# A change to a kernel

A Trainium2 kernel in raw Bass. Each change is traced through the code before it is run; then its result is given, and at the end why.

## The inputs

From the reference program:

~~~python
kernel_name = 'mk_xattn_ffn_d2_seqx_r8_df4a0a'
~~~

The reference program's inputs, by name, type and shape:

~~~text
x: float32 [64, 64, 128]
ctx_768: float32 [64, 64, 96]
mask_BxS_bf1: bool [64, 64]
mask_BxS2_bf1: bool [64, 64]
L0_xattn_Wq: float32 [128, 128]
L0_xattn_Wk: float32 [96, 128]
L0_xattn_Wv: float32 [96, 128]
L0_xattn_W_film_in: float32 [128, 256]
L0_xattn_b_film_in: float32 [256]
L0_xattn_W_film_out: float32 [128, 256]
L0_xattn_b_film_out: float32 [256]
L0_xattn_g_norm_in: float32 [128]
L0_xattn_b_norm_in: float32 [128]
L0_xattn_g_norm_out: float32 [128]
L0_xattn_b_norm_out: float32 [128]
L0_xattn_g_ffn: float32 [128]
L0_xattn_b_ffn: float32 [128]
L0_xattn_W1: float32 [128, 512]
L0_xattn_b1: float32 [512]
L0_xattn_W2: float32 [512, 128]
L0_xattn_b2: float32 [128]
L0_xattn_log_dt: float32 [128]
L0_xattn_A_re: float32 [128, 64]
L0_xattn_A_im: float32 [128, 64]
L0_xattn_C_re: float32 [128, 64]
L0_xattn_C_im: float32 [128, 64]
L0_xattn_D_skip: float32 [128]
L0_xattn_mod_gate: float32 []
L0_ffn_rw1: float32 [128, 512]
L0_ffn_rb1: float32 [512]
L0_ffn_rw2: float32 [512, 8]
L0_ffn_rb2: float32 [8]
L0_ffn_ew1: float32 [8, 128, 512]
L0_ffn_eb1: float32 [8, 512]
L0_ffn_ew2: float32 [8, 512, 128]
L0_ffn_eb2: float32 [8, 128]
L1_xattn_Wq: float32 [128, 128]
L1_xattn_bq: float32 [128]
L1_xattn_Wk: float32 [96, 128]
L1_xattn_bk: float32 [128]
L1_xattn_Wv: float32 [96, 128]
L1_xattn_bv: float32 [128]
L1_xattn_Wo: float32 [128, 128]
L1_xattn_bo: float32 [128]
L1_xattn_scale: float32 [1]
L1_ffn_Wg: float32 [8, 128]
L1_ffn_W1: float32 [8, 256, 128]
L1_ffn_b1: float32 [8, 256]
L1_ffn_A1: float32 [8, 16, 128]
L1_ffn_B1: float32 [8, 256, 16]
L1_ffn_W2: float32 [8, 128, 256]
L1_ffn_b2: float32 [8, 128]
L1_ffn_A2: float32 [8, 16, 256]
L1_ffn_B2: float32 [8, 128, 16]
L1_ffn_W3: float32 [8, 256, 128]
L1_ffn_b3: float32 [8, 256]
L1_ffn_A3: float32 [8, 16, 128]
L1_ffn_B3: float32 [8, 256, 16]
~~~

## The kernel

This version passes the check below. Parts that the changes do not touch are left out, as marked.

~~~python
from contextlib import ExitStack
import numpy as np
import concourse.bass as bass
from concourse import mybir
F32 = mybir.dt.float32
U8 = mybir.dt.uint8
I32 = mybir.dt.int32
U32 = mybir.dt.uint32
F32R = mybir.dt.float32r
ALU = mybir.AluOpType
ACT = mybir.ActivationFunctionType
AX = mybir.AxisListType
P = 128
B, T, D = 64, 64, 128
# ... lines 15 to 25 left out
NS = 64
# ... lines 27 to 29 left out
HE = 256
R = 16
STILE = 256
NTILE = 2 * B * T // STILE + NE - 1
SROWS = (NE - 1) * B * T + NTILE * STILE
SPARE = 2 * B * T
ROW = D + 2
DE = D + NE
EPS = 1e-5
MASKED = -1e30
TAKEN = -3e38
TWO_PI = 2.0 * np.pi
ROUND = float(1.5 * 2 ** 23)
VEC = {}
for _name, _n in (("L0_xattn_b1", 4), ("L0_ffn_rb1", 4), ("L1_xattn_bq", 1), ("L1_xattn_bk", 1),
                  ("L1_xattn_bv", 1), ("L0_xattn_g_ffn", 1), ("L0_xattn_b_ffn", 1),
                  ("L0_ffn_eb1", 32),
                  ("L1_ffn_b1", 16), ("L1_ffn_b3", 16)):
    VEC[_name] = (sum(n for _, n in VEC.values()), _n)
NVEC = sum(n for _, n in VEC.values())
class Steps:
    def __init__(self, eng, sem):
        self.eng, self.sem, self.n = eng, sem, 0
    def did(self, ins):
        ins.then_inc(self.sem, 1)
        self.n += 1
    def wait(self):
        self.eng.wait_ge(self.sem, self.n)
    def then(self, ins):
        self.did(ins)
        self.wait()
    def passed(self):
        self.eng.sem_inc(self.sem, 1)
        self.n += 1
        self.wait()
    def clear(self):
        self.wait()
        self.eng.sem_clear(self.sem)
        self.n = 0
class Marks:
    def __init__(self, eng, sem):
        self.eng, self.sem, self.n = eng, sem, 0
    def did(self, ins):
        ins.then_inc(self.sem, 1)
        self.n += 1
        return self.n
    def wait(self, n):
        self.eng.wait_ge(self.sem, n)
class Chip:
    def __init__(self, nc, ctx):
        self.nc, self.ctx = nc, ctx
        self.own, self.before = [], []
    def sb(self, name, shape, dt=F32, ctx=None):
        return (ctx or self.ctx).enter_context(self.nc.sbuf_tensor(name, shape, dt))
    def ps(self, name, shape, ctx, dt=F32):
        return ctx.enter_context(self.nc.psum_tensor(name, shape, dt))
    def sem(self, name):
        self.own.append(self.nc.alloc_semaphore(name=name))
        return self.own[-1]
    def end_phase(self, by=None):
        for h in self.own:
            (by or self.nc.sync).sem_clear(h)
        for h in self.before:
            self.nc.release_semaphore(h)
        self.own, self.before = [], self.own
class Tile:
    def __init__(self, t, k, j, fixed):
        self.t, self.k, self.j, self.fixed = t, k, j, fixed
    def by(self, d):
        q = self.j + d
        return Tile(self.t + d, self.k + q // 2, q % 2, self.fixed)
    def real(self):
        return not self.fixed or 0 <= self.t < NT
def sweep(eng, slot, first, lo, hi, last):
    for t in range(first, lo):
        slot(Tile(t, t // 2, t % 2, True))
    with eng.Fori(0, (hi - lo) // 2) as i:
        for q in range(2):
            slot(Tile(i * 2 + (lo + q), i + (lo + q) // 2, (lo + q) % 2, False))
    for t in range(hi, last):
        slot(Tile(t, t // 2, t % 2, True))
def march(slot, first, last):
    for t in range(first, last):
        slot(Tile(t, t // 2, t % 2, True))
def after(eng, sem, n):
    if not isinstance(n, int) or n > 0:
        eng.wait_ge(sem, n)
def wide(ap, shape):
    return ap.to_broadcast(shape)
def block_statistics(dve, step, src, w):
    for k in range(TB):
        step.did(dve.bn_stats(w["st"][:, k, :], src[:, k, :]))
    step.wait()
    for k in range(TB):
        m = dve.bn_aggr(w["mv"][:, k, :], w["st"][:, k, :])
    return m
def inverse_root(pool, step, w, done):
    v, r = w["v"][:], w["rstd"][:]
    step.then(pool.tensor_scalar(v, w["mv"][:, :, 1], EPS, None, ALU.add))
    n = v.shape[1]
    pool.tensor_tensor(r, v, w["half"][:, 0:n], ALU.pow).then_inc(done, 1)
def normalise_block(dve, out, src, w):
    for k in range(TB):
        m = dve.tensor_scalar(out[:, k, :], src[:, k, :], w["mv"][:, k, 0:1], w["rstd"][:, k:k + 1], ALU.subtract, ALU.mult)
    return m
class Fold:
    NC = HE // P
    DEPTH = 2
    FACTORS = 13 * 16
    def __init__(self, C, A, G, ctx):
        self.A, self.G = A, G
# ... lines 141 to 151 left out
    def load_factors(self, sp, part):
        A, NC = self.A, self.NC
# ... lines 154 to 215 left out
class Kernel:
# ... lines 217 to 220 left out
        def units(at, n, pattern=None, **k):
# ... lines 222 to 246 left out
    def more(self, step, eng, z, a, factor, room):
        if a == 1:
            self.times(step, eng, self.one(z, 1), self.one(z, 0), factor, room)
        else:
            by = tuple(wide(q.unsqueeze(1), [P, a, NS]) for q in factor)
            self.times(step, eng, self.powers(z, a, a), self.powers(z, 0, a), by, room, a)
# ... lines 253 to 268 left out
def setup(nc, C, A, G):
    K = G.kernel
    with ExitStack() as ctx:
# ... lines 272 to 285 left out
        with nc.Block() as block:
            @block.sync
            def _(sp):
# ... lines 289 to 305 left out
                rows = A["ctx_768"].rearrange("b t d -> (b t) d")
                for t in range(AT_HAND):
                    sp.dma_start(G.ring[t][:], rows[t * P:(t + 1) * P, :]).then_inc(s["rest"], 16)
                sp.wait_ge(s["memory"], 2)
                own = G.dskip[:]
                pitch = own.ap[0][0]
                sp.dma_start(bass.AP(own.tensor, own.offset, [[8 * pitch, 16], [1, 8]]),
# ... lines 313 to 445 left out
def first_attention(nc, C, A, G):
    scale = 1.0 / float(np.sqrt(DH0).astype(np.float32))
    with ExitStack() as ctx:
# ... lines 449 to 455 left out
        rs, at, abd = two("rs", [P, 2, H0]), G.at0["at"], G.at0["abd"]
# ... lines 457 to 465 left out
        s = {n: C.sem("att0_" + n) for n in (
            "turned", "turned_sb", "qk", "qk_sb", "scores", "scores_kept", "scores_sb", "max", "diff", "exp",
            "attn", "attn_turned", "attn_sb", "u", "u_sb", "film", "film_sb", "mod",
            "ctx_kept", "weights", "dve", "pool", "toeplitz", "normal", "gated", "film_rows",
# ... lines 470 to 487 left out
        with nc.Block() as block:
            @block.sync
            def _(sp):
                def rows(t):
                    return ctx_v[bass.ds(t * P, P), :]
                def slot(x):
                    c = x.by(RING - 2)
                    if c.real() and c.t >= AT_HAND:
                        after(sp, s["u"], c.t - RING + 1)
                        sp.dma_start(cs[c.t % RING][:], rows(c.t)).then_inc(loaded[c.t % RING], 16)
# ... lines 498 to 523 left out
            def _(pool):
# ... lines 525 to 558 left out
                def slot(x):
                    j, a, c, m, n = x.j, x.by(3), x.by(-4), x.by(-1), x.by(1)
# ... lines 561 to 571 left out
                    if m.real():
                        pool.wait_ge(s["weights"], m.t + 1)
# ... lines 574 to 593 left out
            def _(pe):
# ... lines 595 to 623 left out
                def slot(x):
                    turn, qk, score, attn, vec, film = (x.by(d) for d in (3, 2, 1, -1, -2, -3))
# ... lines 626 to 665 left out
            def _(act):
# ... lines 667 to 694 left out
                def slot(x):
                    turn, qk, attn, vec, film, score, n = (x.by(d) for d in (3, 2, -1, -2, -3, 1, KEPT))
# ... lines 697 to 715 left out
                    if qk.real():
# ... lines 717 to 720 left out
                        for h in range(H0):
                            rows = slice(DH0 * h, DH0 * h + DH0)
                            m = copy(kb[j][rows, :, h, :], psa[j][rows, 384:512].rearrange("p (b g) -> p b g", b=2))
# ... lines 724 to 736 left out
            def _(dve):
# ... lines 738 to 744 left out
                own = Marks(dve, s["dve"])
                flat = lambda m: m[:].rearrange("p h g -> p (h g)")
                last = {}
                def top(x, r, src, ready):
                    marks = []
                    for h in range(H0):
                        if r > 0:
                            own.wait(ready[h])
# ... lines 753 to 755 left out
                        else:
                            marks.append(own.did(mx))
                    return marks
                def replace(x, r, src, h, found):
                    if r == 0 and h == H0 - 1:
                        dve.wait_ge(s["max"], x.t + 1)
                    else:
                        own.wait(found[h])
                    return own.did(dve.match_replace(wk_[x.j][:, h, :], m8[x.j][:, h, r, :], src[:, h, :], TAKEN))
                def slot(x):
                    t, j, p = x.t, x.j, x.by(-1)
                    if p.real():
                        dve.wait_ge(s["exp"], p.t + 1)
                        after(dve, s["attn"], p.t - 1)
                        own.wait(last[p.t])
                        masked = own.did(dve.scalar_tensor_tensor(flat(pr[p.j]), flat(wk_[p.j]), TAKEN / 3, flat(ee[p.j]),
# ... lines 772 to 775 left out
                    if p.real():
                        own.wait(masked)
                        summed = own.did(dve.tensor_reduce(rs[p.j][:, 0, :], pr[p.j][:], AX.X, ALU.add))
                    if x.real():
                        done = [replace(x, 0, sc[j], h, found) for h in range(2)]
                    if p.real():
                        own.wait(summed)
                        inverse = own.did(dve.reciprocal(rs[p.j][:, 1, :], rs[p.j][:, 0, :]))
                    if x.real():
                        done += [replace(x, 0, sc[j], h, found) for h in range(2, 3)]
                    if p.real():
                        own.wait(inverse)
                        if p.t == 0:
                            dve.wait_ge(s["side_kept"], made("mask"))
                        dve.tensor_tensor(rs[p.j][:, 1, :], rs[p.j][:, 1, :], wide(G.tmask[:, p.t:p.t + 1], [P, H0]), ALU.mult).then_inc(s["weights"], 1)
# ... lines 791 to 803 left out
def convolution(nc, C, A, G):
    CH = 16
    NG = D // CH
    with ExitStack() as ctx:
# ... lines 808 to 810 left out
        s = {n: C.sem("conv_" + n) for n in ("y", "y_film", "y_shift", "y_sum", "padded", "weights")}
        with nc.Block() as block:
            @block.sync
            def _(sp):
# ... lines 815 to 822 left out
                for dst, src in loads:
                    sp.dma_start(dst, src).then_inc(s["weights"], 16)
                sp.wait_ge(s["weights"], 16 * len(loads))
# ... lines 826 to 834 left out
            def _(pe):
                for g in range(NG):
                    after(pe, s["y_film"], g - 3)
                    for c in range(CH):
                        for b2 in range(2):
                            rows = slice(T * b2, T * b2 + T)
                            mm = pe.matmul(psy[g % 4][rows, c, :], G.toe[rows, g * CH + c, :], G.XM[rows, :, g * CH + c],
# ... lines 842 to 857 left out
def combine_rows(nc, C, G):
    with ExitStack() as ctx:
# ... lines 860 to 877 left out
        with nc.Block() as block:
# ... lines 879 to 998 left out
def first_mlp_and_router(nc, C, A, G):
# ... lines 1000 to 1002 left out
    with ExitStack() as ctx:
# ... lines 1004 to 1018 left out
        count_i, count = (C.sb("rt_count" + n, [P, P], dt=k, ctx=ctx) for n, k in (("_i", I32), ("", F32)))
# ... lines 1020 to 1036 left out
        s = {n: C.sem("mlp_" + n) for n in (
            "xs", "turned", "xf", "y", "y_taken", "biased", "xn", "turned1", "xf1", "logits", "logits_sb", "summed", "lg", "pick",
            "d", "exp", "sel", "pos", "dve", "pool", "counts", "zeros", "cleared", "rows",
# ... lines 1040 to 1059 left out
        with nc.Block() as block:
            @block.sync
            def _(sp):
# ... lines 1063 to 1071 left out
                rows = G.rows.rearrange("(p t) d -> p t d", p=P)
                for j in range(2):
                    expert_weights(sp, A, G, j, s["experts"])
                for b in range(NBLK):
                    sp.wait_ge(s["xn"], b + 1)
                    sp.dma_start(rows[:, b * TB:(b + 1) * TB, :], G.XT[:, b * TB:(b + 1) * TB, :]).then_inc(s["rows"], 16)
                sp.wait_ge(s["cleared"], 4 * 16)
                sp.wait_ge(s["rows"], NBLK * 16)
# ... lines 1080 to 1082 left out
            def _(pool):
# ... lines 1084 to 1095 left out
                for t in range(-2, NBLK + 1):
# ... lines 1097 to 1100 left out
                    if blk(t + 2):
                        rows = slice((t + 2) * TB, (t + 3) * TB)
                        pool.wait_ge(s["xs"], t + 3)
                        pool.tensor_tensor(G.XT[:, rows, :], G.XT[:, rows, :], wide(b2[:].unsqueeze(1), [P, TB, D]), ALU.add)
                        pool.tensor_tensor(G.X[:, rows, :], G.X[:, rows, :], wide(bout[:].unsqueeze(1), [P, TB, D]), ALU.add).then_inc(s["biased"], 1)
# ... lines 1106 to 1281 left out
                        step.then(TT(scores, mine["oh"][k], chosen, ALU.mult))
                        step.then(dve.tensor_reduce(slot[:, k * NT + first:k * NT + last], scores, AX.X, ALU.add))
                    slots, highs, lows = (m[:].rearrange("p (k t) -> p k t", k=2)[:, :, batch] for m in (slot, high, low))
                    step.then(TS(highs, slots, 1.0 / P, -64.5 / P, ALU.mult, ALU.add))
                    step.then(TS(highs, highs, ROUND, None, ALU.add))
                    step.then(TS(highs, highs, ROUND, None, ALU.subtract))
                    step.did(dve.scalar_tensor_tensor(lows, highs, -float(P), slots, ALU.mult, ALU.add))
                    mine = [slice(k * NT + first, k * NT + last) for k in range(2)]
                    for c in mine:
                        step.did(TT(column[:, c, :], wide(count[:, 0:NS2].unsqueeze(1), [P, n, NS2]), wide(high[:, c].unsqueeze(2), [P, n, NS2]),
                                    ALU.is_equal))
                    step.wait()
                    step.did(TS(lows, lows, -1.0, None, ALU.add))
                    for c in mine:
                        m = TT(given[:, c, :], column[:, c, :], wide(name[:, c].unsqueeze(2), [P, n, NS2]), ALU.mult)
                    m.then_inc(s["named"], 1)
                    step.wait()
                    for q, columns in row_parts(i):
                        a, k = columns.start, len(columns)
                        TT(row[q][:, a % QUARTER:a % QUARTER + k, :], wide(count[:].unsqueeze(1), [P, k, P]),
                           wide(low[:, a:a + k].unsqueeze(2), [P, k, P]), ALU.is_equal).then_inc(s["row"], 1)
                names = pstab
                dve.wait_ge(s["table"], 1)
                step.did(TS(second[:], names, float(B * T) + 0.5, None, ALU.is_gt))
                step.then(TS(vacant[:], names, 0.5, None, ALU.is_lt))
                step.did(dve.scalar_tensor_tensor(source[:], second[:], -float(B * T), names, ALU.mult, ALU.add))
                step.then(TT(home[:], vacant[:], spare[:], ALU.mult))
                step.did(TS(source[:], source[:], -1.0, 0.0, ALU.add, ALU.max))
                step.then(TT(home[:], home[:], names, ALU.add))
                step.did(dve.tensor_copy(G.source[:], source[:]))
                step.then(dve.tensor_copy(G.home[:], home[:]))
def expert_weights(sp, A, G, e, done):
    sp.dma_start(G.ew1[e % 2][:], A["L0_ffn_ew1"][e]).then_inc(done, 16)
    sp.dma_start(G.ew2[e % 2][:], A["L0_ffn_ew2"][e].rearrange("(c p) d -> p c d", p=P)).then_inc(done, 16)
def first_experts(nc, C, A, G):
    eb1 = VEC["L0_ffn_eb1"][0]
    S = CAP // P
    with ExitStack() as ctx:
        w1, w2 = G.ew1, G.ew2
        AHEAD = 4
        xr = [C.sb(f"ex_rows{j}", [P, S, D], ctx=ctx) for j in range(AHEAD)]
        xt = [C.sb(f"ex_turned{j}", [D, CAP], ctx=ctx) for j in range(2)]
        hs = [C.sb(f"ex_hs{j}", [P, 4, CAP], ctx=ctx) for j in range(2)]
        ys = [C.sb(f"ex_ys{j}", [P, S, D], ctx=ctx) for j in range(2)]
        b2 = C.sb("ex_b2", [1, NE, D], ctx=ctx)
        psh = [C.ps(f"ex_psh{c}", [P, CAP], ctx) for c in range(4)]
        pst = C.ps("ex_pst", [P, CAP], ctx)
        psy = [C.ps(f"ex_psy{j}", [P, S, D], ctx) for j in range(2)]
        s = {n: C.sem("ex_" + n) for n in ("turned", "turned_sb", "y", "y_sb", "b2", "later", "zero")}
        h_ps = [C.sem(f"ex_h_ps{c}") for c in range(4)]
        h_sb = [C.sem(f"ex_h_sb{c}") for c in range(4)]
# ... lines 1333 to 1339 stand in the diff
                for e in range(2, NE):
                    sp.wait_ge(s["y"], e - 1)
                    expert_weights(sp, A, G, e, loaded[e % 2])
                m = G.att
                later = [(m["w" + k][:, 0:D], A["L1_xattn_W" + k]) for k in "qkvo"]
                later += [(m["bo"][:], A["L1_xattn_bo"].partition_broadcast(P)), (m["scale"][:], A["L1_xattn_scale"].partition_broadcast(P))]
                later += [(G.moe["wg"][:], A["L1_ffn_Wg"])]
                later += [(G.moe["bd"][32 * k:32 * k + NE, k, :], A["L1_ffn_b2"]) for k in range(TB)]
                n13, n2 = 2 * HE, HE // P * D
                kept = G.folded.rearrange("e p w -> p e w")
                for m, n in enumerate("13"):
                    v = VEC["L1_ffn_b" + n][0]
                    later += [(kept[:, :, n13 + n2 + 2 * m:n13 + n2 + 2 * m + 2], G.vec[:, v:v + 2 * NE].rearrange("p (e c) -> p e c", e=NE))]
                sp.wait_ge(s["zero"], 1)
                for dst, src in later:
                    sp.dma_start(dst, src).then_inc(s["later"], 16)
                sp.wait_ge(s["later"], 16 * len(later))
            @block.gpsimd
            def _(pool):
                def fetch(e):
                    after(pool, s["turned"], e - AHEAD + 1)
                    for k in range(S):
                        pool.indirect_dma_start(xr[e % AHEAD][:, k, :], None, G.rows,
                                                bass.IndirectOffsetOnAxis(ap=G.source[:, S * e + k:S * e + k + 1], axis=0)
                                                ).then_inc(rows[e % AHEAD], 16)
                for e in range(AHEAD):
                    fetch(e)
                for e in range(NE):
                    j = e % 2
                    pool.wait_ge(s["y_sb"], e + 1)
                    for k in range(S):
                        pool.indirect_dma_start(G.planes, bass.IndirectOffsetOnAxis(ap=G.home[:, S * e + k:S * e + k + 1], axis=0),
                                                ys[j][:, k, :], None).then_inc(kept[j], 16)
                    if e + AHEAD < NE:
                        fetch(e + AHEAD)
                for j in range(2):
                    pool.wait_ge(kept[j], NE // 2 * S * 16)
            @block.tensor
            def _(pe):
                def turn(e):
                    pe.wait_ge(rows[e % AHEAD], (e // AHEAD + 1) * S * 16)
                    after(pe, s["turned_sb"], e)
                    for k in range(S):
                        mm = pe.transpose(pst[:, k * P:(k + 1) * P], xr[e % AHEAD][:, k, :], G.ident[:])
                    mm.then_inc(s["turned"], 1)
                turn(0)
                for e in range(NE):
                    j = e % 2
# ... lines 1388 to 1413 left out
            def _(dve):
                def keep_rows(e):
                    j = e % 2
                    dve.wait_ge(s["y"], e + 1)
                    after(dve, kept[j], e // 2 * S * 16)
# ... lines 1419 to 1423 left out
                    dve.tensor_copy(xt[e % 2][:], pst[:]).then_inc(s["turned_sb"], 1)
                    if e > 0:
                        keep_rows(e - 1)
                keep_rows(NE - 1)
def second_attention_and_router(nc, C, A, G):
    bqi, bki = (VEC["L1_xattn_" + n][0] for n in ("bq", "bk"))
    HG = 4
    NP = H1 // 2
    NB = 3
    with ExitStack() as ctx:
        def two(name, shape, dt=F32):
            return [C.sb(f"a1_{name}{j}", shape, dt, ctx=ctx) for j in range(2)]
        wq, wk, wv, wo, sca = (G.att[n] for n in ("wq", "wk", "wv", "wo", "scale"))
        gs, bd, cst, cols = (G.moe[n] for n in ("gs", "bd", "cst", "cols"))
        bqs, neg = (C.sb("a1_" + n, [P, 1], ctx=ctx) for n in ("bqs", "neg"))
        m4 = C.sb("a1_m4", [P, HG], ctx=ctx)
        bk4 = C.sb("a1_bk4", [P, HG], ctx=ctx)
        ones = C.sb("a1_ones", [P, 2, 2, 2, DH1], ctx=ctx)
        vb = two("vb", [P, 2 * NP * 32])
        qt, kr, kb = two("qt", [P, P]), two("kr", [P, P]), two("kb", [P, 2, HG, T])
        mx, dd, pp = two("mx", [P, H1]), two("dd", [P, H1, T]), two("pp", [P, H1, T])
        pt = two("pt", [P, NP, P])
        rt, of = two("rt", [P, P]), two("of", [P, P])
        rb = [C.sb(f"r2_rows{j}", [P, 2, TB, ROW], ctx=ctx) for j in range(NB)]
        full = {n: C.sb("r2_" + n, [P, NT] + k, ctx=ctx) for n, k in (
            ("st", [6]), ("mv", [2]), ("v", []), ("nm", []), ("rstd", []), ("shift", []), ("mc", [NE]), ("lg", [NE]), ("e", [NE]), ("idx", []),
            ("m0", []), ("m1", []), ("d", []), ("q", []), ("sel", [NE]), ("pos", [NE]))}
        gate = C.sb("r2_gate", [P, 2, NT], ctx=ctx)
        oh, prod = C.sb("r2_oh", [P, NBLK, 2, TB, NE], ctx=ctx), C.sb("r2_prod", [P, NBLK, 2, TB, NE], ctx=ctx)
        gx = [C.sb(f"r2_gx{k}", [P, NBLK, TB, NE], ctx=ctx) for k in range(2)]
        slotf, slot = (C.sb("r2_slot" + n, [P, NBLK, 2, TB], dt, ctx=ctx) for n, dt in (("f", F32), ("u", U32)))
        run = C.sb("r2_run", [P, NT + 1, NE], ctx=ctx)
        first = C.sb("r2_first", [P, NE], ctx=ctx)
        home_i = C.sb("r2_home", [P, 2, NT], I32, ctx=ctx)
        tile_i, tile_f = C.sb("r2_tile_i", [P, NTILE], I32, ctx=ctx), C.sb("r2_tile_f", [P, NTILE], ctx=ctx)
        n_t = [C.sb(f"r2_tiles{j}", [P, NE], ctx=ctx) for j in range(2)]
        past, begun = (C.sb("r2_" + n, [P, NTILE, NE - 1], ctx=ctx) for n in ("past", "begun"))
        exp_of, exp_at = (C.sb("r2_" + n, [P, NTILE], ctx=ctx) for n in ("of", "at"))
        gt = C.sb("r2_gt", [P, NBLK, P], ctx=ctx)
        psx = C.ps("a1_psx", [P, 512], ctx)
        pss = [C.ps(f"a1_pss{h}", [P, 2, 512], ctx) for h in range(2)]
        psp = [C.ps(f"a1_psp{h}", [P, 4, P], ctx) for h in range(2)]
        pso = C.ps("a1_pso", [P, 512], ctx)
        psr = pso[:, 448:448 + TB * NE]
        psn = psx[:, 0:NE]
        s = {n: C.sem("a1_" + n) for n in (
            "ready", "zero", "qkv", "based", "v_sb", "q_sb", "k_sb", "kb",
            "scores", "lowest", "centred", "exp", "turned", "turned_sb", "inverse", "o", "of", "y", "x", "pool")}
        r = {n: C.sem("r2_" + n) for n in (
            "iota", "lg", "var", "root", "rows", "d", "exp", "sel", "ranks", "pos", "counted",
            "slot", "gs", "gturned", "gt", "bias", "bias_sum", "dve")}
        sent = [C.sem(f"r2_sent{j}") for j in range(NB)]
        def vb_rows(j, odd):
            whole = vb[j][:]
            return bass.AP(whole.tensor, whole.offset + T * odd * whole.ap[0][0] + DH1 * odd,
                           [[whole.ap[0][0], T], [64, NP], [48, 2], [1, DH1]])
        def tiles(b):
            return slice(b * TB, (b + 1) * TB)
        def part(b):
            return {k: m[:, tiles(b)] for k, m in full.items()} | {"half": G.half}
        def due(x, lag):
            b, rest = divmod(x.t - lag - (TB - 1), TB)
            return b if rest == 0 and 0 <= b < NBLK else None
        def outcome(t):
            return pss[1][:, 0, :] if t == NT - 1 else pso
        def result(t):
            return {NT - 3: pss[0][:, 0, 0:DE], NT - 2: pss[0][:, 1, 0:DE], NT - 1: pss[0][:, 0, 0:DE]}.get(t, pso[:, 2 * P:2 * P + DE])
        def rank_place(b):
            return {LAST - 1: pss[1][:, 1, 0:TB * NE], LAST: psp[0][:, 0, 0:TB * NE]}.get(b, psr)
        def done(x, lag):
# ... lines 1494 to 1500 stand in the diff
                step.then(pool.memset(m4[:], 1.0))
                for g in range(4):
                    rows = m4[32 * g:32 * g + 32, :]
                    step.then(pool.affine_select(out=rows, in_=rows, compare_op=ALU.is_ge, fill=0.0,
                                                 base=0, pattern=[[-DH1, HG]], channel_multiplier=1))
                    step.then(pool.affine_select(out=rows, in_=rows, compare_op=ALU.is_ge, fill=0.0,
                                                 base=DH1 - 1, pattern=[[DH1, HG]], channel_multiplier=-1))
                pool.sem_inc(s["zero"], 1)
                for j in range(2):
                    step.then(pool.memset(vb[j][:], 0.0))
                step.then(pool.memset(ones[:], 0.0))
                for pair in range(2):
                    for odd in range(2):
                        step.then(pool.memset(ones[T * odd:T * odd + T, pair, pair, odd, :], 1.0))
                pool.sem_inc(s["zero"], 1)
                pool.iota(home_i[:], pattern=[[B * T, 2], [1, NT]], base=0, channel_multiplier=NT).then_inc(r["iota"], 1)
                pool.iota(tile_i[:], pattern=[[1, NTILE]], base=0, channel_multiplier=0).then_inc(r["iota"], 1)
                pool.wait_ge(s["ready"], 1)
                def root(b):
                    w = part(b)
                    pool.wait_ge(r["var"], b + 1)
                    step.did(pool.tensor_scalar(w["v"], w["mv"][:, :, 1], EPS, None, ALU.add))
                    step.then(pool.tensor_scalar(w["nm"], w["mv"][:, :, 0], -1.0, None, ALU.mult))
                    step.then(pool.tensor_tensor(w["rstd"], w["v"], w["half"][:, 0:TB], ALU.pow))
                    pool.tensor_tensor(w["shift"], w["nm"], w["rstd"], ALU.mult).then_inc(r["root"], 1)
                def add_constant(b):
                    rows = G.XE[:, tiles(b), :]
                    pool.tensor_tensor(rows, rows, wide(cst[:].unsqueeze(1), [P, TB, DE]), ALU.add).then_inc(s["based"], 1)
                def slot_of(x):
                    a = x.by(3)
                    if a.real():
                        pool.wait_ge(s["k_sb"], a.t + 1)
                        after(pool, s["scores"], 2 * (a.t - 1))
                        k = kr[a.j][:].rearrange("p (b k) -> p b k", b=2)
                        for h in range(HG):
                            m = pool.tensor_scalar(kb[a.j][:, :, h, :], k, m4[:, h:h + 1], bk4[:, h:h + 1], ALU.mult, ALU.add)
                            if h < HG - 1:
                                step.then(m)
                        m.then_inc(s["kb"], 1)
                        pool.wait_ge(s["kb"], a.t + 1)
                    if x.by(1).real() and (x.t + 1) % TB == 0:
                        add_constant((x.t + 1) // TB)
                    if due(x, 3) is not None:
                        root(due(x, 3))
                    b, t = divmod(x.t - PLACE - (TB - 1), TB)
                    if 0 <= b < NBLK:
                        if t == 0:
                            pool.wait_ge(r["rows"], b + 1)
                            pool.wait_ge(r["slot"], b + 1)
                        send(b, t)
                def send(b, t):
                    for k in range(2):
                        pool.indirect_dma_start(G.slots, bass.IndirectOffsetOnAxis(ap=slot[:, b, k, t:t + 1], axis=0),
                                                rb[b % NB][:, k, t, :], None).then_inc(sent[b % NB], 16)
# ... lines 1555 to 1557 left out
                for b in (LAST - 1, LAST):
                    pool.wait_ge(r["rows"], b + 1)
# ... lines 1560 to 1564 left out
                for j in range(NB):
                    pool.wait_ge(sent[j], 2 * TB * 16 * len(range(j, NBLK, NB)))
            @block.tensor
            def _(pe):
                def slot_of(x):
                    a, g, c, d = x.by(3), x.by(1), x.by(-1), x.by(-2)
                    if g.real():
# ... lines 1572 to 1574 left out
                        for half in range(2):
                            if half == 1:
                                after(pe, s["exp"], 2 * g.t)
                            for b in range(2):
                                for h in range(2):
                                    rows = slice(64 * half + 32 * h, 64 * half + 32 * h + 32)
                                    mm = pe.matmul(pss[half][T * b:T * b + T, h, 0:HG * T], qt[g.j][rows, T * b:T * b + T],
                                                   kb[g.j][rows, b, :, :], start=True, stop=True)
# ... lines 1583 to 1677 left out
            def _(act):
# ... lines 1679 to 1695 left out
                def keep_rows(b, k):
                    t = b * TB + k
                    act.activation(rb[b % NB][:, :, k, 0:D], wide(G.X[:, t:t + 1, :], [P, 2, D]), ident,
                                   scale=full["rstd"][:, t:t + 1], bias=full["shift"][:, t:t + 1])
                def slot_of(x):
                    a, g = x.by(3), x.by(1)
# ... lines 1702 to 1718 left out
                    if due(x, LG) is not None:
                        b = due(x, LG)
                        act.wait_ge(r["root"], b + 1)
                        after(act, sent[b % NB], 2 * TB * 16 * (b // NB))
# ... lines 1723 to 1731 left out
                def keep_places(b):
                    h = rb[b % NB][:, :, :, D:D + 1].bitcast(U32).rearrange("p k t a -> p k (t a)")
                    act.activation(h, home_i[:, :, tiles(b)], ACT.Copy).then_inc(r["rows"], 1)
# ... lines 1735 to 1745 left out
                for b in (LAST - 1, LAST):
                    act.wait_ge(r["root"], b + 1)
                    after(act, sent[b % NB], 2 * TB * 16 * (b // NB))
# ... lines 1749 to 1758 left out
            def _(dve):
# ... lines 1760 to 1801 left out
                def place(b):
# ... lines 1803 to 1811 left out
                    dve.wait_ge(r["rows"], b + 1)
                    dve.tensor_copy(rb[b % NB][:, :, :, D + 1:D + 2].rearrange("p k t a -> p k (t a)"), gate[:, :, tiles(b)]).then_inc(r["slot"], 1)
# ... lines 1814 to 1833 left out
                def slot_of(x):
                    g, c, d, n = x.by(1), x.by(-1), x.by(-2), x.by(-3)
# ... lines 1836 to 1910 left out
                centre_logits(LAST - 1)
                dve.wait_ge(r["lg"], LAST)
                choose_first(LAST - 1)
                choose_second(LAST - 1)
                add_result(t1)
                normalise(t2)
                place_ranks(LAST - 1)
                place(LAST - 1)
                normalise(t3)
                add_result(t2)
                for n in (t0, t1, t2):
                    statistics(n)
                add_result(t3)
                statistics(t3)
                step.wait()
                for n in (t0, t1, t2, t3):
                    m = dve.bn_aggr(full["mv"][:, n.t, :], full["st"][:, n.t, :])
                m.then_inc(r["var"], 1)
                means(LAST)
                centre_logits(LAST)
                dve.wait_ge(r["lg"], LAST + 1)
                choose_first(LAST)
                choose_second(LAST)
                place_ranks(LAST)
                place(LAST)
                gates(0)
                gates(1)
                table()
                for b in range(NBLK):
                    dve.wait_ge(r["bias"], b + 1)
                    rows = G.X[:, tiles(b), :]
                    TT(rows, rows, pss[b // 2 % 2][:, b % 2, :].rearrange("p (k d) -> p k d", d=D), ALU.add).then_inc(r["bias_sum"], 1)
def second_experts(nc, C, A, G):
    NC = HE // P
    S = STILE // P
    NX, NW, NY = 12, 8, 6
    WF = 2 * HE + NC * D + 4
    with ExitStack() as ctx:
        def some(n, name, shape, dt=F32):
            return [C.sb(f"e1_{name}{j}", shape, dt, ctx=ctx) for j in range(n)]
        xr, wf, ys = some(NX, "xr", [P, S, ROW]), some(NW, "wf", [P, WF]), some(NY, "ys", [P, S, D])
        wh, wl = some(2, "wh", [D, 2, NC, P], F32R), some(2, "wl", [D, 2, NC, P], F32R)
        XH, XL = some(2, "XH", [D, STILE], F32R), some(2, "XL", [D, STILE], F32R)
        sg, hh = some(2, "sg", [P, NC, STILE]), some(2, "hh", [P, NC, STILE])
        away, home = some(2, "away", [P, S]), some(NY, "home", [P, S], U32)
        psh = [[C.ps(f"e1_ps{m}{c}", [P, STILE], ctx) for c in range(NC)] for m in (1, 3)]
        psy = [C.ps(f"e1_psy{j}", [P, S, D], ctx) for j in range(2)]
        pst = [C.ps(f"e1_pst{j}", [P, STILE], ctx) for j in range(2)]
        s = {n: C.sem("e1_" + n) for n in ("y", "y_sb", "turned", "x_high", "x_low", "w_high", "w_low", "away")}
        h_ps = [[C.sem(f"e1_h{m}_ps{c}") for c in range(NC)] for m in (1, 3)]
        silu = [C.sem(f"e1_silu{c}") for c in range(NC)]
        hh_sb = [C.sem(f"e1_hh{c}") for c in range(NC)]
# ... lines 1963 to 1969 stand in the diff
                    e = sp.value_load(G.tiles[0:1, 0, i:i + 1], min_val=0, max_val=NE - 1)
                    row = sp.value_load(G.tiles[0:1, 1, i:i + 1], min_val=0, max_val=SROWS - STILE)
                    if i >= NX:
                        sp.wait_ge(kept[(i - NX) % NY], ((i - NX) // NY + 1) * S * 16)
                    sp.dma_start(xr[i % NX][:], G.slots[bass.ds(row, STILE), :].rearrange("(p k) w -> p k w", k=S)).then_inc(rows[i % NX], 16)
                    after(sp, s["y"], i - NW + 1)
                    after(sp, hh_sb[NC - 1], i - NW + 1)
                    sp.dma_start(wf[i % NW][:], G.folded[bass.ds(e, 1), :, :].rearrange("a p w -> p (a w)")).then_inc(weights[i % NW], 16)
            @block.tensor
            def _(pe):
                def turn(i):
                    pe.wait_ge(rows[i % NX], (i // NX + 1) * 16)
                    after(pe, s["x_low"], i - 1)
                    for k in range(S):
                        mm = pe.transpose(pst[i % 2][:, k * P:(k + 1) * P], xr[i % NX][:, k, 0:D], G.ident[:])
                    mm.then_inc(s["turned"], 1)
                def product(i):
                    j = i % 2
                    after(pe, s["y_sb"], i - 1)
                    for c in range(NC):
                        pe.wait_ge(hh_sb[c], i + 1)
                        for k in range(S):
                            mm = pe.matmul(psy[j][:, k, :], hh[j][:, c, k * P:(k + 1) * P], wf[i % NW][:, 2 * HE + c * D:2 * HE + (c + 1) * D],
                                           start=(c == 0 and k == 0), stop=(c == NC - 1), skip_group_check=True)
                    mm.then_inc(s["y"], 1)
                turn(0)
                for i in range(NTILE):
                    j = i % 2
                    if i + 1 < NTILE:
                        turn(i + 1)
                    pe.wait_ge(s["x_low"], i + 1)
                    pe.wait_ge(s["w_low"], i + 1)
                    for c in range(NC):
                        for m in range(2):
                            after(pe, hh_sb[c], i)
                            pe.matmul(psh[m][c][:], wh[j][:, m, c, :], XH[j][:], start=True, stop=False)
                            pe.matmul(psh[m][c][:], wh[j][:, m, c, :], XL[j][:], start=False, stop=False)
                            pe.matmul(psh[m][c][:], wl[j][:, m, c, :], XH[j][:], start=False, stop=True).then_inc(h_ps[m][c], 1)
                    if i > 0:
                        product(i - 1)
                product(NTILE - 1)
            @block.scalar
            def _(act):
                act.preload_act_table(ACT.Silu)
                def high(i):
                    act.wait_ge(weights[i % NW], (i // NW + 1) * 16)
                    after(act, h_ps[1][NC - 1], i - 1)
                    act.activation(wh[i % 2][:], w13(i), ACT.Copy).then_inc(s["w_high"], 1)
                    act.wait_ge(s["turned"], i + 1)
                    act.activation(XH[i % 2][:], pst[i % 2][:], ACT.Copy).then_inc(s["x_high"], 1)
                high(0)
                for i in range(NTILE):
                    if i + 1 < NTILE:
                        high(i + 1)
                    for c in range(NC):
# ... lines 2025 to 2027 left out
                        act.activation(sg[i % 2][:, c, :], psh[0][c][:], ACT.Silu, bias=wf[i % NW][:, k:k + 1]).then_inc(silu[c], 1)
            @block.gpsimd
            def _(pool):
                for i in range(NTILE):
                    pool.wait_ge(s["y_sb"], i + 1)
                    for k in range(S):
                        pool.indirect_dma_start(G.pair, bass.IndirectOffsetOnAxis(ap=home[i % NY][:, k:k + 1], axis=0),
                                                ys[i % NY][:, k, :], None).then_inc(kept[i % NY], 16)
                for j in range(NY):
                    pool.wait_ge(kept[j], S * 16 * len(range(j, NTILE, NY)))
            @block.vector
            def _(dve):
# ... lines 2040 to 2045 left out
                def take(i):
                    dve.wait_ge(s["y"], i + 1)
                    after(dve, kept[i % NY], i // NY * S * 16)
                    named = xr[i % NX][:, :, D:D + 1].bitcast(U32).rearrange("p k a -> p (k a)")
                    dve.tensor_scalar(away[i % 2][:], named, SPARE - 0.5, float(STILE * i), ALU.is_ge, ALU.mult).then_inc(s["away"], 1)
                    dve.wait_ge(s["away"], i + 1)
                    dve.tensor_tensor(home[i % NY][:], named, away[i % 2][:], ALU.add)
                    for k in range(S):
                        m = dve.tensor_scalar(ys[i % NY][:, k, :], psy[i % 2][:, k, :], xr[i % NX][:, k, D + 1:D + 2], None, ALU.mult)
                    m.then_inc(s["y_sb"], 1)
                low(0)
                for i in range(NTILE):
                    if i + 1 < NTILE:
                        low(i + 1)
                    for c in range(NC):
# ... lines 2061 to 2064 left out
                        dve.scalar_tensor_tensor(hh[i % 2][:, c, :], psh[1][c][:], wf[i % NW][:, k:k + 1], sg[i % 2][:, c, :],
# ... lines 2066 to 2069 left out
def combine_pairs(nc, C, G):
    with ExitStack() as ctx:
# ... lines 2072 to 2077 left out
        with nc.Block() as block:
# ... lines 2079 to 2098 left out
def program(nc, A, out, last=99):
    with ExitStack() as ctx:
        C, G = Chip(nc, ctx), Globals()
        G.kd = nc.dram_tensor("s4d_kernel", (D, P), F32, kind="Internal").ap()
        G.rows = nc.dram_tensor("rows", (B * T, D), F32, kind="Internal").ap()
        G.planes = nc.dram_tensor("planes", (1 + 2 * B * T + NE * CAP, D), F32, kind="Internal").ap()
        G.slots = nc.dram_tensor("expert_slots", (SROWS, ROW), F32, kind="Internal").ap()
        G.folded = nc.dram_tensor("folded_weights", (NE, P, 2 * HE + HE // P * D + 4), F32, kind="Internal").ap()
# ... lines 2107 to 2118 left out
        G.tmask = C.sb("tmask", [P, NT])
        G.mg = C.sb("mg", [P, 1])
        G.dt = C.sb("dt", [P, 1])
        G.rstd2 = C.sb("rstd2", [P, NT])
        G.half = C.sb("minus_half", [P, NT])
        G.mlp = {n: C.sb("mlp_" + n, k) for n, k in (("w1", [D, HID]), ("rw1", [D, HID]), ("w2", [P, HID // P, D]),
                 ("rw2", [P, HID // P, 32]), ("b2", [P, D]), ("gout", [P, D]), ("bout", [P, D]), ("rb2", [P, NE]))}
        with ExitStack() as early:
            G.XM = C.sb("XM", [P, NT, D], ctx=early)
            G.FO = C.sb("FO", [P, NT, 256], ctx=early)
            G.pen = C.sb("pen", [P, NT, T], ctx=early)
            G.gin = C.sb("gin", [P, D], ctx=early)
            G.bin = C.sb("bin", [P, D], ctx=early)
            G.wq = C.sb("wq", [P, P], ctx=early)
            G.wk = C.sb("wk", [DC, P], ctx=early)
            G.wv = C.sb("wv", [DC, D], ctx=early)
            G.filmw = C.sb("filmw", [DC + 1, 512], ctx=early)
            G.toe = C.sb("toe", [P, D, T], ctx=early)
            with ExitStack() as first:
                G.dskip, G.sign = C.sb("dskip", [P, 8], ctx=first), C.sb("sign", [P, 1], ctx=first)
                G.at0 = {n: [C.sb(f"{n}{j}", k, ctx=first) for j in range(2)] for n, k in (
                    ("kb", [P, 2, H0, T]), ("abd", [P, P]), ("at", [P, P]), ("us", [DC + 1, P]))}
                G.ring = [C.sb(f"cs{j}", [P, DC], ctx=first) for j in range(RING)]
                G.norm = {"mv": G.FO[:, NT - 5, 0:2 * NT].rearrange("p (t k) -> p t k", k=2),
                          "rstd": G.FO[:, NT - 5, 2 * NT:3 * NT], "shift": G.FO[:, NT - 5, 3 * NT:4 * NT]}
                G.kernel, G.fold = Kernel(G), Fold(C, A, G, first)
                setup(nc, C, A, G)
                C.end_phase()
                if last >= 1:
                    first_attention(nc, C, A, G)
                    C.end_phase()
            if last >= 2:
                convolution(nc, C, A, G)
                C.end_phase()
        with ExitStack() as late:
            G.XF = C.sb("XF", [D, B * T], ctx=late)
            G.source, G.home = (C.sb(n, [P, NE * CAP // P], dt=U32, ctx=late) for n in ("slot_source", "slot_home"))
            G.prob = C.sb("prob", [P, 2, NT], ctx=late)
            G.ew1 = [C.sb(f"ew1{j}", [D, HID], ctx=late) for j in range(2)]
            G.ew2 = [C.sb(f"ew2{j}", [P, 4, D], ctx=late) for j in range(2)]
            if last >= 3:
                first_mlp_and_router(nc, C, A, G)
                C.end_phase()
            tail = late.enter_context(ExitStack())
            G.att = {n: C.sb("a1_" + n, k, ctx=tail) for n, k in (("wq", [D, D]), ("wk", [DC, D]), ("wv", [DC, D]), ("wo", [D, DE]),
                     ("bo", [P, D]), ("scale", [P, 1]))}
            G.moe = {n: C.sb("e1_" + n, k, ctx=tail) for n, k in (("bd", [P, TB, D]), ("gs", [P, NBLK, TB, 32]), ("wg", [NE, D]), ("wgt", [D, NE]),
                     ("cst", [P, DE]), ("cols", [P, NE]))}
            G.tiles = C.sb("tile_table", [P, 2, NTILE], I32, ctx=tail)
            if last >= 6:
                first_experts(nc, C, A, G)
                C.end_phase(nc.gpsimd)
            if last >= 7:
                combine_rows(nc, C, G)
                C.end_phase()
            if last >= 9:
                second_attention_and_router(nc, C, A, G)
                C.end_phase(nc.gpsimd)
                second_experts(nc, C, A, G)
                C.end_phase(nc.gpsimd)
                combine_pairs(nc, C, G)
                C.end_phase()
_OUT = ((B, T, D), "float32")
def kernel(**inputs):
    import concourse.bacc as bacc
    from concourse.bass_utils import run_bass_kernel_spmd
    nc = bacc.Bacc("TRN2", target_bir_lowering=False, num_devices=1)
    arrays, args = {}, {}
    for name, a in inputs.items():
        a = np.ascontiguousarray(a)
        arrays[f"in_{name}"] = a
        args[name] = nc.dram_tensor(f"in_{name}", a.shape, mybir.dt.from_np(a.dtype), kind="ExternalInput").ap()
    out = nc.dram_tensor("out_0_dram", _OUT[0], mybir.dt.from_np(np.dtype(_OUT[1])), kind="ExternalOutput").ap()
    program(nc, args, out)
    r = run_bass_kernel_spmd(nc, [arrays], core_ids=[0])
    return r.results[0]["out_0_dram"]
~~~

## The check

Each version is built for the chip and then run in the instruction-level simulator with its race detector on. The run must end, and the outputs must be finite and agree with the reference within bounds. A version can fail by a data race, a semaphore race, a deadlock, NaN or inf, wrong values, a read of memory that it has not written, or a refusal by the build. The simulator fills memory that was never written with NaN and refuses most reads of bytes that still belong to an earlier tile. The race detector takes semaphore waits and drains, with what follows from them, as order. Queue order serves between TensorE's matmuls and transposes, except in the row-tile case below; on another engine it does not order a compute instruction's write after an earlier compute instruction's read, whatever the distance. It also counts as data races, when nothing orders them, two engines on one PSUM bank and 32-partition quadrant, reads included; two matmuls from different row tiles of one tiling mode into one bank and quadrant; and two Pool instructions in which different Q7 cores both read or both write the same 16 partitions, the cores being counted from each operand's start partition. A wait on an engine's compute instruction covers its earlier compute instructions. Most reads of SBUF or PSUM bytes last written under another tensor's name are refused, padding included.

## Change 1, to the kernel above

~~~diff
--- before.py
+++ after.py
@@ -1333,7 +1333,7 @@
         loaded = [C.sem(f"ex_weights{j}") for j in range(2)]
         rows = [C.sem(f"ex_rows_loaded{j}") for j in range(AHEAD)]
         kept = [C.sem(f"ex_kept{j}") for j in range(2)]
-        with nc.Block() as block:
+        with nc.Block(no_gpsimd_drain=True) as block:
             @block.sync
             def _(sp):
                 sp.dma_start(b2[:], A["L0_ffn_eb2"].rearrange("(a e) d -> a e d", a=1)).then_inc(s["b2"], 16)
@@ -1494,7 +1494,7 @@
             return max(0, min(NBLK, (x.t - 1 - lag - (TB - 1)) // TB + 1))
         LG, SEL, PLACE = 4, 5, 6
         LAST = NBLK - 1
-        with nc.Block() as block:
+        with nc.Block(no_gpsimd_drain=True) as block:
             @block.gpsimd
             def _(pool):
                 step = Steps(pool, s["pool"])
@@ -1963,7 +1963,7 @@
         rows, weights, kept = ([C.sem(f"e1_{n}{j}") for j in range(k)] for n, k in (("rows", NX), ("weights", NW), ("kept", NY)))
         def w13(i):
             return wf[i % NW][:, 0:2 * HE].rearrange("d (m c p) -> d m c p", m=2, c=NC)
-        with nc.Block() as block:
+        with nc.Block(no_gpsimd_drain=True) as block:
             @block.sync
             def _(sp):
                 for i in range(NTILE):
~~~

### Trace

1. The diff, hunk by hunk:
- `first_experts`: `nc.Block()` becomes `nc.Block(no_gpsimd_drain=True)`. By its name the argument drops the Pool drain at block end. No buffer, bank, shape or index is altered.
- `second_attention_and_router`: the same argument.
- `second_experts`: the same argument.

What must hold without that drain: every Pool instruction and Pool-issued DMA has landed before `C.end_phase(nc.gpsimd)` clears the phase's semaphores and before the next phase reuses the SBUF.

2. `first_experts`, the fetches. Does a fetch remain in flight at block end? `fetch(e)` issues S gathers, each `.then_inc(rows[e % AHEAD], 16)`. PE executes `pe.wait_ge(rows[e % AHEAD], (e // AHEAD + 1) * S * 16)` in `turn(e)`. For e=0 that is S*16 on `rows[0]`, and for e=4 it is 2*S*16 on the same semaphore. The second fetch on a slot waits for `s["turned"]`: for e=4, `e - AHEAD + 1` = 1. `s["turned"]` is therefore already 1, so PE has passed its first wait on that slot before the second S increments start. The call to `turn` for later e is in left-out lines. However, the printed `fetch(e + AHEAD)` and the DVE copy that follows each turn need every one of them. A gather thus ends before PE consumes it.

3. `first_experts`, the scatters. For each e, S scatters add 16 each to `kept[e % 2]`. Pool closes with `pool.wait_ge(kept[j], NE // 2 * S * 16)` for j = 0 and 1. Each j gets NE/2 experts, so the threshold is the full count and no scatter is left out. The Trainium skill's page on DMA says the full completion increment means that all the data landed, so `G.planes` is written before Pool reaches its end. The index reads of `G.home` and the reads of `ys` belong to those same DMAs. Pool issues no compute instruction here.

4. `second_attention_and_router`, the scatters. `send(b, t)` issues two DMAs of 16 on `sent[b % NB]`, so a block of TB tiles gives 2*TB*16. The end waits are `2 * TB * 16 * len(range(j, NBLK, NB))` for j = 0, 1, 2. The `len` is exactly the number of blocks with b % 3 = j: j=0 counts blocks 0, 3, 6 and so on. All of `rb`'s readers and the writes of `G.slots` are therefore covered, including the blocks LAST-1 and LAST that are sent after the loop, in part in unseen lines.

5. The same phase, Pool compute. Can an instruction that nobody waited for survive the block?
- The memsets and affine_selects go through `step.then`, which waits.
- The last `kb` write is followed by `pool.wait_ge(s["kb"], a.t + 1)`.
- In `root`, the unwaited `step.did` on `v` is covered by the next `step.then`. The last instruction increments `r["root"]`, and ACT waits for `b + 1`, including LAST through the printed tail loop.
- The iotas increment `r["iota"]` and `add_constant` increments `s["based"]`; their waiters are in left-out lines. The later `step` waits on Pool also cover both kinds: the rules say a wait on an engine's compute instruction covers its earlier compute instructions. `root(LAST)` comes after the last `add_constant`, and ACT's wait on it covers that instruction.

6. `second_experts`. Pool issues only scatters, `.then_inc(kept[i % NY], 16)`, S per tile. The tail waits for `S * 16 * len(range(j, NTILE, NY))` for each of NY = 6 slots. For j=0 that counts tiles 0, 6, 12 and so on, the full total. `G.pair` is complete before Pool ends.

7. The clears. Pool runs `sem_clear` on every semaphore of the phase. Is a clear ordered after the last increments and waits? For `kept` and `sent`, Pool's own full-count waits stand in front of it in its program. Some waits of other engines, such as Sync's on `later`, need the barrier at block end. The argument names a GpSimd drain only, and nothing printed removes the meeting of the engines. The builder's text for that is not printed. Direct `pool.sem_inc(s["zero"], 1)` increments are sequencer work issued earlier on the clearing queue.

8. Weighing. No operand, space or value changes. The riskiest new access is the next phase's read of the scattered DRAM rows, notably `G.planes` after `first_experts`; `pool.wait_ge(kept[j], NE // 2 * S * 16)` closes it, with its counterparts closing `G.slots` and `G.pair`. What remains is a semaphore race at the clears if the argument weakens more than its name says. The forecast is a pass.

Verdict before the run: it passes the check (chance of passing: 88 in 100).

### Result

The version failed with a semaphore race.

~~~text
SemaphoreRace: Pool (I-8921) drains, which waits for semaphore $252  to reach 128, the software DGE's count for the DMAs it queued on it, but the semaphore is at 0 after being decremented or cleared by Pool (I-8405) without a dma_reset: on hardware Pool is still waiting (dma_reset the semaphore before clearing it).
~~~

## Trying a fix

Pool's drain I-8921 still expects 128 on $252, the count of software-DGE DMAs queued there, but Pool's clear I-8405 left 0. `first_experts` queues gathers on `rows` and scatters on `kept`. Its block no longer drains Pool, so `end_phase(nc.gpsimd)` clears them while the DGE keeps its count. The drain is likely that of `combine_rows`, whose `nc.Block()` keeps it. With NE = 8, `rows` totals 32*S and `kept` 64*S: 128 fits either, by the unprinted `CAP`. The first hunk set it off. Full-count waits complete the data, not this bookkeeping. Each semaphore needs a `dma_reset` before its clear. `end_phase` is the one place that also serves `sent` and the second `kept`, the same slip under the other two hunks.

~~~diff
--- before.py
+++ after.py
@@ -89,4 +89,6 @@
     def end_phase(self, by=None):
         for h in self.own:
+            if by:
+                by.dma_reset(range(h.num, h.num + 1))
             (by or self.nc.sync).sem_clear(h)
         for h in self.before:
~~~

Pool resets the DGE's count for each semaphore before clearing it, in all three changed phases, so a later drain has no stale 128 to wait for. Phases cleared by Sync keep their draining blocks. `dma_reset` takes a `range`, here of one number; the risks are the handle's `num` and an order that the reset needs but the shortened block end lacks. The message asks for this call, so a pass is more likely. Chance of passing: 76 in 100.

The patched version passed the check.

The run confirms that a `dma_reset` before each Pool clear removes the reported race; it was not run on a chip. The patch cures the fault and keeps all three arguments. It adds a `dma_reset` for every semaphore that Pool clears: "Each semaphore needs a `dma_reset`" is too wide, since only software-DGE semaphores such as `kept` do. The line that sets `NE` is left out; 8 follows from the 16 columns of `L1_ffn_b1`, which the code reads as `2 * NE`. No run tested one hunk alone, and the message names neither the phase nor the semaphore behind $252, so that the first hunk set it off is inferred from the counts.

## Why change 1 failed

By the message, a later Pool drain waits for the count that the software DGE keeps per semaphore, and a `dma_reset` has to precede a clear that comes ahead of that drain. Before the change, the drain at the end of `nc.Block()` came before `C.end_phase(nc.gpsimd)` ran `sem_clear`.

The message says that Pool would still be waiting on hardware, so a chip would hang; not run on a chip.

The trace in hindsight. Step 7 went wrong. It says "Pool's own full-count waits stand in front of it in its program" and takes that as enough for the clear. Those waits show that the data landed; they do not discharge the count that a later drain checks. The step assumed that removing a drain only removes a wait, and did not ask which drain comes next. Step 1 had already set that incomplete test: its list of what must hold without the drain asks only that the work has landed before the clear.

The printed code shows the order: `end_phase(nc.gpsimd)` clears everything in `self.own`, `kept`, `rows` and `sent` among them, and `combine_rows` and `combine_pairs` still use plain `nc.Block()`. The trace stopped at each block's end instead of following these semaphores into the next phase. That the DGE's count outlives the clear is known only from the message, though. The patched version leaves those waits as they were and adds only the reset.

The end counts in steps 3, 4 and 6 hold and are beside the point. Step 8 named a semaphore race at the clears, but tied it to the argument weakening "more than its name says". Dropping the drain was enough.

To carry over. When a change removes Pool's drain from a block, follow each semaphore that its software-DGE DMAs increment to the next Pool drain. A clear or a decrement in between that leaves the semaphore below the count the drain waits for, without a `dma_reset`, fails even after a wait for the full count.
